# A change to a kernel

A Trainium2 kernel in Tile for eight cores. Each change is traced through the code before it is run; then its result is given, and at the end why.

## The inputs

From the reference program:

~~~python
kernel_name = 'mk_macaron_d1_jaxref_r8_ecfd3b'
~~~

The reference program's inputs, by name, type and shape, before any split over the cores:

~~~text
L0_attn_x: bfloat16 [8, 256, 128]
L0_attn_Wq: bfloat16 [512, 128]
L0_attn_Wk: bfloat16 [512, 128]
L0_attn_Wv: bfloat16 [1024, 128]
L0_attn_Wg: bfloat16 [1024, 128]
L0_attn_Wo: bfloat16 [128, 1024]
L0_attn_gn_weight: bfloat16 [1024]
L0_attn_gn_bias: bfloat16 [1024]
L0_ffn_ln1_g: bfloat16 [128]
L0_ffn_ln1_b: bfloat16 [128]
L0_ffn_w_qkv: bfloat16 [128, 384]
L0_ffn_b_qkv: bfloat16 [384]
L0_ffn_w_o: bfloat16 [128, 128]
L0_ffn_b_o: bfloat16 [128]
L0_ffn_ln2_g: bfloat16 [128]
L0_ffn_ln2_b: bfloat16 [128]
L0_ffn_gate_w: bfloat16 [128, 8]
L0_ffn_gate_b: bfloat16 [8]
L0_ffn_W1: bfloat16 [8, 128, 512]
L0_ffn_b1: bfloat16 [8, 512]
L0_ffn_W2: bfloat16 [8, 512, 128]
L0_ffn_b2: bfloat16 [8, 128]
~~~

## The kernel

This version passes the check below. Parts that the changes do not touch are left out, as marked.

~~~python
from types import SimpleNamespace
import numpy as np
import ml_dtypes
import concourse.bass as bass
import concourse.tile as tile
from concourse import mybir
F32 = mybir.dt.float32
BF = mybir.dt.bfloat16
I32 = mybir.dt.int32
AF = mybir.ActivationFunctionType
ALU = mybir.AluOpType
AX = mybir.AxisListType
EPS = 1e-5
LIMIT = 60.0
SC = 8.0 ** -0.5
CF = 0.25
KB = 1.0 / (128.0 * CF)
MESH = ("core_a", "core_b", "hbm")
def input_shard_spec():
    return {"L0_attn_x": (MESH, None, None)}
def _tables():
    p = np.arange(128)
# ... lines 23 to 37 left out
def kernel(tc, ins, outs):
    nc = tc.nc
    out = outs[0]
    I = {k.replace("L0_", ""): v for k, v in ins.items()}
    with tc.sbuf_pool(name="w", bufs=1) as W, tc.sbuf_pool(name="act", bufs=1) as P, \
# ... lines 43 to 45 left out
        def pa(dt=F32):
            cnt[0] += 1
            return PA.tile([128, 1024], dt, tag="A", name=f"pa{cnt[0]}")
        def pb(dt=F32, n=512):
            cnt[0] += 1
            return PB.tile([128, n], dt, tag="B", name=f"pb{cnt[0]}")
        def sb(shape, dt, name):
            cnt[0] += 1
            return P.tile(shape, dt, name=f"{name}_{cnt[0]}")
        def wt(shape, dt, name):
            return W.tile(shape, dt, name=name)
        with tc.manual_schedule():
            body(nc, tc, I, W, R2, RH, pa, pb, sb, wt)
            x3 = body.x3
            every = W.tile([128, 8, 2, 128], BF, name="every")
# ... lines 61 to 67 left out
def body(nc, tc, I, W, R2, RH, pa, pb, sb, wt):
    V, S, G, T = nc.vector, nc.scalar, nc.gpsimd, nc.tensor
    with tc.manual_schedule():
        S.preload_act_table_set("natural_log_exp_and_others")
        tab_d = nc.inline_tensor(_tables(), name="tab_d")
        x0 = wt([128, 2, 128], BF, "x0")
        vb = wt([128, 8], BF, "vb")
        vg = wt([8, 2, 128], BF, "vg")
# ... lines 76 to 80 left out
        wo_f = wt([128, 128], BF, "wo_f")
        gw_b = wt([128, 8], BF, "gw_b")
        gb_bc = wt([128, 8], BF, "gb_bc")
        b2r = wt([8, 128], BF, "b2r")
        nv = wt([128, 8, 128], BF, "nv")
        wqT = wt([128, 2, 2, 512], BF, "wqT")
        wgT = wt([128, 1024], BF, "wgT")
        tab = wt([128, 4, 2, 2, 256], BF, "tab")
        woT = wt([128, 8, 128], BF, "woT")
        def ld(dst, src):
            nc.sync.dma_start(out=dst, in_=src)
        def ldv(c0, name, n=1):
            nc.sync.dma_start(out=vb[:, c0:c0 + n], in_=I[name].rearrange("(c p) -> p c", p=128),
                              allow_slow_non_contiguous=True)
        def ldt(dst, name):
            nc.sync.dma_start_transpose(out=dst, in_=I[name][:, :])
        def ldw1(e, n):
            e = slice(e, e + n)
            nc.sync.dma_start(out=w1[:, e], in_=I["ffn_W1"][e].rearrange("e d f -> d e f"))
        def ldw2(e, n):
            e = slice(e, e + n)
            nc.sync.dma_start(out=w2[:, e], in_=I["ffn_W2"][e].rearrange("e (p j) d -> p e j d", j=4))
        def ldb1(e, n):
            nc.sync.dma_start(out=b1b[:, e:e + n, :].rearrange("p e f -> p (e f)"),
                              in_=I["ffn_b1"][e:e + n].rearrange("e f -> (e f)").rearrange("(o n) -> o n", o=1)
                              .to_broadcast([128, 512 * n]))
        def ldgb():
            nc.sync.dma_start(out=gb_bc[:],
                              in_=I["ffn_gate_b"].rearrange("(o d) -> o d", o=1).to_broadcast([128, 8]))
        def ldtab(ot):
            nc.sync.dma_start(out=tab[:, ot].rearrange("p b c t -> p (b c t)"), in_=tab_d[:, 1024 * ot:1024 * ot + 1024])
# ... lines 112 to 126 left out
        def c_m16():
            G.affine_select(out=m16[:], in_=ones[:, 0:16], pattern=[[-8, 16]], compare_op=ALU.is_ge, fill=0.0, base=0,
                            channel_multiplier=1)
            G.affine_select(out=m16[:], in_=m16[:], pattern=[[8, 16]], compare_op=ALU.is_ge, fill=0.0, base=7,
                            channel_multiplier=-1)
        def c_id():
            G.affine_select(out=ident[:], in_=ones[:], pattern=[[-1, 128]], compare_op=ALU.is_equal, fill=0.0, base=0,
                            channel_multiplier=1)
        def c_eps():
            V.memset(epsc[:, 0:1], EPS)
            V.memset(epsc[:, 1:2], EPS * EPS)
        def c_warm():
            V.memset(warm[:], 0.0)
# ... lines 140 to 142 left out
        def heat(n):
            if n:
                wp = pb()
                T.matmul(wp[:], lhsT=warm[:, 0:128], rhs=warm[:], start=True, stop=True)
        vc = wt([128, 7], F32, "vc")
        def col(i):
            return vc[:, i:i + 1]
        def c_vb():
            V.tensor_copy(vc[:, 0:5], vb[:, 0:5])
        def c_v9(n):
            G.memset(v9s[n][:], 1.0)
        def c_idf():
            G.tensor_copy(identf[:], ident[:])
        def c_cen():
            G.tensor_scalar_add(cen[:], ident[:], -1.0 / 128)
        def c_lc():
            G.tensor_copy(vc[:, 5:7], vb[:, 5:7])
            G.tensor_scalar_mul(bkb[:], vb[:, 6:7], KB)
            G.tensor_scalar(LC[:], cen[:], col(5), bkb[:], ALU.mult, ALU.add)
        def c_cb(i):
            c = (4, 6, 7)[i]
            G.tensor_copy(cb_[:, i, :], vb[:, c:c + 1].to_broadcast([128, 128]))
        def c_safe(n):
            G.memset(safes[n][:], 0.0)
        def c_gwg():
            G.tensor_scalar_mul(gwg[:], gw_b[:], col(5))
        def c_ebig():
            G.memset(ebig[:], 0.0)
            G.memset(ebig[:].rearrange("p h c -> p (h c)")[:, 0:1024:129], 1.0 / 128)
        def c_sel():
            G.affine_select(out=sel[:], in_=ones[:].unsqueeze(1).to_broadcast([128, 8, 128]),
                            pattern=[[-1, 8], [0, 128]], compare_op=ALU.is_equal, fill=0.0, base=0,
                            channel_multiplier=1)
        def c_cmask():
            G.affine_select(out=cmask[:], in_=ones[:], pattern=[[1, 128]], compare_op=ALU.is_ge, fill=0.0, base=0,
                            channel_multiplier=-1)
# ... lines 179 to 184 left out
        LC = wt([128, 128], BF, "LC")
# ... lines 186 to 192 left out
        def w1m(e):
            pp["w1", e] = ps = pb()
            T.matmul(ps[:], lhsT=LC[:], rhs=w1[:, e, :], start=True, stop=True)
        def w1e(e):
            V.scalar_tensor_tensor(w1a[:, e, :], b1b[:, e, :], KB, pp["w1", e][:], ALU.mult, ALU.add)
        def wocm():
            pp["woc"] = ps = pb()
            T.matmul(ps[:, 0:128], lhsT=woTf[:], rhs=cen[:], start=True, stop=True)
        def woce(eng):
            copy(eng, woc[:], pp["woc"][:, 0:128])
        def smallm():
            pp["small"] = ps = pb()
            T.matmul(ps[:, 0:128], lhsT=cb_[:, 0, :], rhs=woc[:], start=True, stop=False)
            T.matmul(ps[:, 0:128], lhsT=cb_[:, 2, :], rhs=cen[:], start=False, stop=True)
            T.matmul(ps[:, 128:256], lhsT=cb_[:, 0, :], rhs=wo_f[:], start=True, stop=False)
            T.matmul(ps[:, 128:256], lhsT=cb_[:, 2, :], rhs=ident[:], start=False, stop=True)
            T.matmul(ps[:, 256:264], lhsT=cb_[:, 1, :], rhs=gw_b[:], start=True, stop=False)
            T.matmul(ps[:, 256:264], lhsT=ident[:], rhs=gb_bc[:], start=False, stop=True)
        def smalle(eng):
            copy(eng, bobs[:], pp["small"][:, 0:264])
        wvT = wt([128, 8, 128], BF, "wvT")
        wow = wt([128, 8, 128], BF, "wow")
        wob = wt([128, 8, 128], BF, "wob")
        gnc = wt([128, 2, 8], F32, "gnc")
        def rotw(w, s, eng):
            o = wqT[:, w, 0, :].rearrange("p (b s i) -> p b s i", s=2, i=32)
            r = wqT[:, w, 1, :].rearrange("p (b s i) -> p b s i", s=2, i=32)
            copy(eng, r[:, :, s, :], o[:, :, 1 - s, :])
        def wvm(half):
            pp["wv", half] = ps = pb()
            for h in range(4):
                T.matmul(ps[:, 128 * h:128 * h + 128], lhsT=nv[:, 4 * half + h, :], rhs=cen[:], start=True, stop=True)
        def wve(half, eng):
            copy(eng, wvT[:, 4 * half:4 * half + 4, :].rearrange("p a b -> p (a b)"), pp["wv", half][:])
# ... lines 227 to 230 left out
        def gne(eng):
            copy(eng, gnc[:].rearrange("p a b -> p (a b)"), pp["gn"][:, 0:16])
        def wosc(i, k, eng):
            hs = slice(4 * k, 4 * k + 4)
            dst = (wow, wob)[i]
            eng.tensor_tensor(out=dst[:, hs], in0=woT[:, hs],
                              in1=gnc[:, i, hs].unsqueeze(2).to_broadcast([128, 4, 128]), op=ALU.mult)
# ... lines 238 to 246 left out
        def ffn(xin, n, last):
# ... lines 248 to 259 left out
            def st(a):
                stats(xin, mv, a)
            def rl2(a):
                rstd(r2[:, a:a + 1], mv[:, a, 1:2], 1.0 + EPS, epsc[:, 1:2])
            def rl1():
                rstd(r1[:], mv[:, :, 1])
            def hn(a):
                V.tensor_scalar(h[:, a, :], xin[:, a, :], mv[:, a, 0:1], r2[:, a:a + 1], ALU.subtract, ALU.mult)
            def ht(a):
                hp[a] = pb(BF, 1024)
                T.transpose(hp[a][:, 0:128], h[:, a, :], ident[:])
            def hte(a, eng):
                if eng is S:
                    S.activation(hT[:, q_(a)], hp[a][:, 0:128], AF.Identity, bias=col(1), scale=col(0))
                else:
                    V.tensor_scalar(hT[:, q_(a)], hp[a][:, 0:128], col(0), col(1), ALU.mult, ALU.add)
            def mask_q(a, eng):
                eng.tensor_tensor(out=q4[:, a], in0=M4[:], in1=qs[:, q_(a)].unsqueeze(1).to_broadcast([128, 4, 128]),
                                  op=ALU.mult)
            def qm(a):
                qp[a] = pb()
                T.matmul(qp[a][:, 0:128], lhsT=wqkv[:, 0:128], rhs=hT[:, q_(a)], start=True, stop=True)
            def km(a):
                if a == 0:
                    qp["k"] = pa()
                T.matmul(qp["k"][:, 512 * a:512 * a + 128], lhsT=wqkv[:, 128:256], rhs=hT[:, q_(a)], start=True,
                         stop=True)
            def vm(a):
                if a == 0:
                    qp["v"] = pa()
                T.matmul(qp["v"][:, 512 * a:512 * a + 128], lhsT=hT[:, q_(a)], rhs=wqkv[:, 256:384], start=True,
                         stop=True)
            def xpv(a, eng):
                eng.tensor_scalar(xp[:, a, :], xin[:, a, :], mv[:, a, 0:1], r1[:, a:a + 1], ALU.subtract, ALU.mult)
            def qe(a, eng):
                copy(eng, qs[:, q_(a)], qp[a][:, 0:128], col(2))
            def ke(a, eng):
                copy(eng, kT[:, q_(a)], qp["k"][:, 512 * a:512 * a + 128])
            def ve(a, eng):
                copy(eng, v9[:, a, :, 0:8], qp["v"][:, 512 * a:512 * a + 128].rearrange("p (h d) -> p h d", d=8))
            PT = shared["PT"]
            on = sb([128, 2, 128], BF, "on")
# ... lines 302 to 305 left out
            sps = {}
            def sc(c):
                a, hg, kt = c // 4, (c // 2) % 2, c % 2
                sps[c] = sp = pa()
                for i in range(2):
                    g = 2 * hg + i
                    ps = slice(32 * g, 32 * g + 32)
                    T.matmul(sp[:, 512 * i:512 * i + 512], lhsT=kT[ps, q_(kt)],
                             rhs=q4[ps, a].rearrange("p h q -> p (h q)"), start=True, stop=True)
            def ex(c):
                a, hg, kt = c // 4, (c // 2) % 2, c % 2
                S.activation(PT[:, kt, a, 8 * hg:8 * hg + 8, :].rearrange("p h q -> p (h q)"), sps[c][:], AF.Exp,
                             scale=SC)
            avs = {}
            def av(a, hg):
                if hg == 0:
                    avs[a] = pb()
                v = avs[a][:, 0:144].rearrange("p (h c) -> p h c", c=9)
                for i in range(8 * hg, 8 * hg + 8):
                    for kt in range(2):
                        T.matmul(v[:, i, :], lhsT=PT[:, kt, a, i, :], rhs=v9[:, kt, i, :], start=(kt == 0),
                                 stop=(kt == 1))
            def avn(a, hg):
                v = avs[a][:, 0:144].rearrange("p (h c) -> p h c", c=9)
                hs = slice(8 * hg, 8 * hg + 8)
                rc = sb([128, 8], F32, "rcf")
                V.reciprocal(rc[:], v[:, hs, 8])
                V.tensor_tensor(out=on[:, a, 64 * hg:64 * hg + 64].rearrange("p (h c) -> p h c", c=8),
                                in0=v[:, hs, 0:8], in1=rc[:].unsqueeze(2).to_broadcast([128, 8, 8]), op=ALU.mult)
            def select(a, hs):
                V.copy_predicated(on[:, a, hs], fl[:, 0:1].to_broadcast([128, hs.stop - hs.start]), safe[:, a, hs])
            bd = {}
            def bound1():
# ... lines 339 to 342 left out
                V.tensor_scalar(bd["pr"][:], ones[:], aq[:, 0:1], aq[:, 1:2], ALU.mult, ALU.mult)
            def bound2m():
                bd["bp"] = bp = pb()
                T.matmul(bp[:, 0:16], lhsT=bd["pr"][:], rhs=m16[:], start=True, stop=True)
            def bound2e():
                bm = sb([128, 1], F32, "bm")
                V.tensor_reduce(out=bm[:], in_=bd["bp"][:, 0:16], axis=AX.X, op=ALU.max)
                V.tensor_scalar(fl[:], bm[:], LIMIT / SC, None, ALU.is_gt)
            def fallback():
                rv = nc.values_load(fl[0:1, 0:1], min_val=0, max_val=1)
                with tc.If(rv != 0):
                    with tc.For_i(0, 16) as hd:
                        sp = pb()
                        tp = pb(BF, 1024)
                        km = R2.tile([128, 256], BF, name="km")
                        V.tensor_tensor(out=km[:], in0=kT[:], in1=m16[:, bass.ds(hd, 1)].to_broadcast([128, 256]),
                                        op=ALU.mult)
                        for a in range(2):
                            T.matmul(sp[:, 0:256], lhsT=qs[:, q_(a)], rhs=km[:], start=True, stop=True)
                            nm = R2.tile([128, 1], F32, name="nm")
                            V.tensor_reduce(out=nm[:], in_=sp[:, 0:256], axis=AX.X, op=ALU.max, negate=True)
                            V.tensor_scalar_mul(nm[:], nm[:], SC)
                            pe = R2.tile([128, 256], BF, name="pe")
                            S.activation(pe[:], sp[:, 0:256], AF.Exp, bias=nm[:], scale=SC)
                            for kt in range(2):
                                T.transpose(tp[:, q_(kt)], pe[:, q_(kt)], ident[:])
                            pt = R2.tile([128, 256], BF, name="pts")
                            V.tensor_copy(pt[:], tp[:, 0:256])
                            avp = sp[:, 256:265]
                            for kt in range(2):
                                T.matmul(avp, lhsT=pt[:, q_(kt)],
                                         rhs=v9[:, kt, bass.ds(hd, 1), :].rearrange("p h c -> p (h c)"),
                                         start=(kt == 0), stop=(kt == 1))
                            rc = R2.tile([128, 1], F32, name="rc")
                            V.reciprocal(rc[:], sp[:, 264:265])
                            V.tensor_scalar_mul(safe[:, a, bass.ds(hd * 8, 8)], sp[:, 256:264], rc[:])
# ... lines 379 to 381 left out
            def o_T(a):
                ops[a] = pb(BF, 1024)
                T.transpose(ops[a][:, 0:128], on[:, a, :], ident[:])
            def o_e(a, eng):
                copy(eng, oT[:, q_(a)], ops[a][:, 0:128])
            def xpc_(a, eng):
                eng.tensor_tensor(out=xpc[:, a, :], in0=xp[:, a, :], in1=bobc, op=ALU.add)
            def bx_(eng):
                eng.tensor_tensor(out=bx[:], in0=xp[:], in1=bob.unsqueeze(1).to_broadcast([128, 2, 128]), op=ALU.add)
                eng.tensor_scalar_mul(bx[:], bx[:], 0.5)
                eng.tensor_tensor(out=bx[:], in0=bx[:], in1=xin[:], op=ALU.add)
            def y_0(a):
                yT[a] = pb()
                T.matmul(yT[a][:, 0:128], lhsT=xpc[:, a, :], rhs=identf[:], start=True, stop=False)
            def y_T(a):
                T.matmul(yT[a][:, 0:128], lhsT=woc[:], rhs=oT[:, q_(a)], start=False, stop=True)
            sy, ys = {}, {}
            def sq(a, eng):
                sy[a] = sb([128, 128], BF, "sqy")
                if eng is S:
                    S.activation(sy[a][:], yT[a][:, 0:128], AF.Square)
                else:
                    ys[a] = sb([128, 128], F32, "ys")
                    V.tensor_copy(ys[a][:], yT[a][:, 0:128])
                    V.tensor_tensor(out=sy[a][:], in0=ys[a][:], in1=ys[a][:], op=ALU.mult)
            def sumsq(a):
                T.matmul(yT[a][:, 128:256], lhsT=ones[:], rhs=sy[a][:], start=True, stop=True)
            rb = {}
            def rs(a):
                rb[a] = sb([128, 128], F32, "rb")
                rstd(rb[a][:], yT[a][:, 128:256], 1.0 / 128)
            def hfe(a):
                hf[a] = sb([128, 128], F32, "hf")
                V.tensor_tensor(out=hf[a][:], in0=yT[a][:, 0:128], in1=rb[a][:], op=ALU.mult)
            def hbe(a, eng):
                hb[a] = sb([128, 128], BF, "hb")
                copy(eng, hb[a][:], hf[a][:], CF)
            lp, ew, acc = {}, {}, sb([128, 2, 128], F32, "acc")
            def gate_mm(a):
                lp[a] = pb()
                T.matmul(lp[a][:, 256:264], lhsT=hf[a][:], rhs=gwg[:], start=True, stop=True)
            gt, ge = {}, {}
            def gate1(a):
                gt[a] = sb([128, 16], F32, "lg")
                V.tensor_tensor(out=gt[a][:, 0:8], in0=lp[a][:, 256:264], in1=gbb, op=ALU.add)
                V.max(out=gt[a][:, 8:16], in_=gt[a][:, 0:8])
                ge[a] = sb([128, 10], F32, "eg")
                V.tensor_scalar(ge[a][:], gt[a][:, 0:10], gt[a][:, 8:9], None, ALU.subtract)
            def gexp(a):
                S.activation(ge[a][:], ge[a][:], AF.Exp)
            def gate2(a):
                em = sb([128, 8], F32, "em")
                V.scalar_tensor_tensor(em[:], gt[a][:, 0:8], gt[a][:, 9:10], ge[a][:, 0:8], ALU.is_ge, ALU.mult)
                den = sb([128, 1], F32, "den")
                V.tensor_scalar(den[:], ge[a][:, 9:10], 2.0, 2.0, ALU.mult, ALU.add)
                rd = sb([128, 1], F32, "rd")
                V.reciprocal(rd[:], den[:])
                ew[a] = sb([128, 8], F32, "ew")
                V.tensor_scalar_mul(ew[a][:], em[:], rd[:])
            ewT = {}
            def base1(a):
                T.transpose(lp[a][0:8, 128:256], ew[a][:], identf[:])
            def base1e(a, eng):
                ewT[a] = sb([8, 128], BF, "ewT")
                if eng is S:
                    S.mul(ewT[a][:], lp[a][0:8, 128:256], 2.0)
                else:
                    eng.tensor_scalar_mul(ewT[a][:], lp[a][0:8, 128:256], 2.0)
            def base2(a):
                T.matmul(lp[a][:, 0:128], lhsT=oT[:, q_(a)], rhs=wo_f[:], start=True, stop=False)
                T.matmul(lp[a][:, 0:128], lhsT=ewT[a][:], rhs=b2r[:], start=False, stop=True)
            def base2e(a):
                V.scalar_tensor_tensor(acc[:, a, :], lp[a][:, 0:128], 0.5, bx[:, a, :], ALU.mult, ALU.add)
            up, hid, dn = {}, {}, {}
            def up_(a, u):
                up[a, u] = p = pa()
                for i in range(2):
                    for j in range(4):
                        T.matmul(p[:, 512 * i + 128 * j:512 * i + 128 * j + 128],
                                 lhsT=w1a[:, 2 * u + i, :].rearrange("p (c j) -> p j c", j=4)[:, j, :], rhs=hb[a][:],
                                 start=True, stop=True)
                hid[a, u] = RH.tile([128, 2, 512], BF, name="hid")
            def act(a, u, split):
                hflat = hid[a, u][:].rearrange("p e f -> p (e f)")
                if split == 1:
                    S.activation(hid[a, u][:, 0, :], up[a, u][:, 0:512], AF.Relu)
                    V.tensor_scalar_max(hid[a, u][:, 1, :], up[a, u][:, 512:1024], 0.0)
                elif split == 2:
                    V.tensor_scalar_max(hflat, up[a, u][:], 0.0)
                else:
                    S.activation(hflat, up[a, u][:], AF.Relu)
            def dn_(a, u):
                dn[a, u] = p = pb()
                for i in range(2):
                    for j in range(4):
                        T.matmul(p[:, q_(i)], lhsT=hid[a, u][:, i, 128 * j:128 * j + 128], rhs=w2[:, 2 * u + i, j, :],
                                 start=(j == 0), stop=(j == 3))
            res = acc if not last else wt([128, 256], BF, "mine")
            def comb(a, e):
                dst = acc[:, a, :]
                if last and e == 7:
                    dst = res[:, q_(a)]
                V.scalar_tensor_tensor(dst, dn[a, e // 2][:, q_(e % 2)], ew[a][:, e:e + 1], acc[:, a, :], ALU.mult,
                                       ALU.add)
            def heat_in(t, a, n):
                if n:
                    p = {"av": avs, "y": yT, "g": lp}[t][a]
                    T.matmul(p[:, 264:512], lhsT=warm[:, 0:128], rhs=warm[:, 0:248], start=True, stop=True)
            return SimpleNamespace(**locals())
        def retention(x1):
# ... lines 492 to 498 left out
            ST = sb([128, 8, 3, 128], BF, "ST")
# ... lines 500 to 504 left out
            def st(a):
                stats(x1, mv, a)
            def ln(a):
                rstd(rr[:, a:a + 1], mv[:, a, 1:2])
            def hn(a):
                V.tensor_scalar(h[:, a, :], x1[:, a, :], mv[:, a, 0:1], rr[:, a:a + 1], ALU.subtract, ALU.mult)
            def ht(a):
                hp[a] = pb(BF, 1024)
                T.transpose(hp[a][:, 0:128], h[:, a, :], ident[:])
            def hte(a, eng):
                copy(eng, hT[:, a:256:2], hp[a][:, 0:128])
            tmps, rps, sps = {}, {}, {}
            def rotm(ot, w):
                rps[ot, w] = ps = pb()
                for c in range(2):
                    T.matmul(ps[:, 256 * c:256 * c + 256], lhsT=wqT[:, w, c, 128 * ot:128 * ot + 128], rhs=hT[:],
                             start=True, stop=True)
            def rotv(ot, w):
                if ot not in tmps:
                    tmps[ot] = sb([128, 2, 2, 256], BF, "rtmp")
                V.tensor_tensor(out=tmps[ot][:, w], in0=rps[ot, w][:].rearrange("p (c t) -> p c t", c=2),
                                in1=tab[:, ot, w], op=ALU.mult)
            def rota(ot, w, eng):
                eng.tensor_tensor(out=qk[:, ot, w], in0=tmps[ot][:, w, 0, :], in1=tmps[ot][:, w, 1, :], op=ALU.add)
            gps, vps = {}, {}
            def gm(i):
                gps[i] = ps = pb()
                for k in range(2):
                    T.matmul(ps[:, 256 * k:256 * k + 256], lhsT=wgT[:, 256 * i + 128 * k:256 * i + 128 * k + 128],
                             rhs=hT[:], start=True, stop=True)
            def ge(i):
                S.activation(sg[:, 2 * i:2 * i + 2, :].rearrange("p a t -> p (a t)"), gps[i][:], AF.Silu)
            def vm(c, a):
                vps[c, a] = ps = pb()
                T.matmul(ps[:], lhsT=hT[:, 128 * a:128 * a + 128],
                         rhs=wvT[:, 4 * c:4 * c + 4, :].rearrange("p a b -> p (a b)"), start=True, stop=True)
            def ve(c, a, eng):
                copy(eng, vt[:, a, 4 * c:4 * c + 4, :].rearrange("p a b -> p (a b)"), vps[c, a][:])
            def score(ot):
                ps = pa()
                for i in range(2):
                    rs_ = slice(64 * i, 64 * i + 64)
                    T.matmul(ps[:, 512 * i:512 * i + 256], lhsT=qk[rs_, ot, 1, 0:128], rhs=qk[rs_, ot, 0, :],
                             start=True, stop=True)
                for i in range(2):
                    rs_ = slice(64 * i, 64 * i + 64)
                    T.matmul(ps[:, 512 * i + 256:512 * i + 384], lhsT=qk[rs_, ot, 1, 128:256],
                             rhs=qk[rs_, ot, 0, 128:256], start=True, stop=True)
                sps[ot] = ps[:].rearrange("p (h b t) -> p h b t", h=2, b=4)
            def mask(ot, eng):
                dst = ST[:, 2 * ot:2 * ot + 2, 0:3:2, :]
                if eng is V:
                    V.tensor_tensor(out=dst, in0=sps[ot][:, :, 0:3:2, :],
                                    in1=cmask[:].unsqueeze(1).unsqueeze(1).to_broadcast([128, 2, 2, 128]), op=ALU.mult)
                else:
                    S.copy(dst, sps[ot][:, :, 0:3:2, :])
                    for i in range(2):
                        G.affine_select(out=ST[:, 2 * ot + i, 0:3:2, :], in_=ST[:, 2 * ot + i, 0:3:2, :],
                                        pattern=[[0, 2], [1, 128]], compare_op=ALU.is_ge, fill=0.0, base=0,
                                        channel_multiplier=-1)
            def offd(ot, eng):
                copy(eng, ST[:, 2 * ot:2 * ot + 2, 1, :], sps[ot][:, :, 1, :])
            ops = {}
            def outp(ot):
                ps = pb()
                for i in range(2):
                    hd = 2 * ot + i
                    T.matmul(ps[:, 256 * i:256 * i + 256], lhsT=vt[:, 0, hd, :],
                             rhs=ST[:, hd, 0:2, :].rearrange("p a t -> p (a t)"), start=True, stop=True)
                    T.matmul(ps[:, 256 * i + 128:256 * i + 256], lhsT=vt[:, 1, hd, :], rhs=ST[:, hd, 2, :],
                             start=False, stop=True, skip_group_check=True)
                ops[ot] = ps
            def square(ot):
                ps = ops[ot]
                S.activation(sqo[:, 2 * ot:2 * ot + 2, :].rearrange("p a t -> p (a t)"), ps[:], AF.Square)
            def ogm(ot):
                ps = ops[ot]
                V.tensor_tensor(out=og[:, 2 * ot:2 * ot + 2, :].rearrange("p a t -> p (a t)"), in0=ps[:],
                                in1=sg[:, 2 * ot:2 * ot + 2, :].rearrange("p a t -> p (a t)"), op=ALU.mult)
            pvs, r8s, prs = {}, {}, {}
            def var(half, k):
                if k == 0:
                    pvs[half] = pb()
                for hd in (4 * half + 2 * k, 4 * half + 2 * k + 1):
                    T.matmul(pvs[half][:, 0:256], lhsT=ebig[:, hd, :], rhs=sqo[:, hd, :], start=(hd == 4 * half),
                             stop=(hd == 4 * half + 3))
            def rnorm(half):
                lv = sb([128, 256], F32, "lv")
                S.activation(lv[:], pvs[half][:, 0:256], AF.Ln, bias=epsc[:, 0:1])
                r8s[half] = r8 = sb([128, 256], BF, "r8")
                S.activation(r8[:], lv[:], AF.Exp, scale=-0.5)
            def bcast(half):
                prs[half] = pr = pa()
                for k in range(4):
                    T.matmul(pr[:, 256 * k:256 * k + 256], lhsT=sel[:, 4 * half + k, :], rhs=r8s[half][:], start=True,
                             stop=True)
            def unorm(half, k):
                pr = prs[half]
                hs = slice(4 * half + 2 * k, 4 * half + 2 * k + 2)
                V.tensor_tensor(out=u[:, hs, :].rearrange("p a t -> p (a t)"),
                                in0=og[:, hs, :].rearrange("p a t -> p (a t)"),
                                in1=pr[:, 512 * k:512 * k + 512], op=ALU.mult)
            yp = [None, None]
            def proj(a, bias, q):
                fst = yp[a] is None
                if fst:
                    yp[a] = pb()
                srcs, wts = (sg, wob) if bias else (u, wow)
                for hd in (2 * q, 2 * q + 1):
                    T.matmul(yp[a][:, 0:128], lhsT=srcs[:, hd, a:256:2], rhs=wts[:, hd, :], start=fst,
                             stop=not bias and hd == 7)
                    fst = False
            def fin(a):
                V.tensor_add(x2[:, a, :], yp[a][:, 0:128], x1[:, a, :])
            return SimpleNamespace(**locals())
        A = ffn(x0, 0, False)
        R = retention(A.acc)
        B = ffn(R.x2, 1, True)
        body.x3 = B.res
        c_warm()
        heat(0)
        c_id()
        heat(0)
        heat(0)
        heat(0)
        heat(1)
        heat(1)
        heat(0)
        heat(0)
        ld(x0[:], I["attn_x"][0].rearrange("(p a) d -> p a d", a=2))
        heat(1)
        c_m16()
        ldv(7, "ffn_b_o")
        c_cb(2)
        c_v9(0)
        A.st(1)
        c_eps()
        A.rl2(1)
        heat(1)
        A.st(0)
        c_M4()
        A.rl2(0)
        ldv(5, "ffn_ln2_g")
        ldv(1, "ffn_ln1_b")
        ldv(2, "ffn_b_qkv", 3)
        ldv(0, "ffn_ln1_g")
        c_cb(0)
        ld(wqkv[:], I["ffn_w_qkv"][:, :])
        ldw1(0, 4)
        ldv(6, "ffn_ln2_b")
        ldb1(0, 4)
        ld(gw_b[:], I["ffn_gate_w"][:, :])
        ldt(wqT[:, 0, 0, :], "attn_Wq")
        ldgb()
        ldw1(4, 2)
        ld(wo_f[:], I["ffn_w_o"][:, :])
        ldt(woTf[:], "ffn_w_o")
        ldw2(0, 4)
        ldw1(6, 2)
        ld(nv[:], I["attn_Wv"].rearrange("(a p) i -> p a i", p=128))
        ld(b2r[:], I["ffn_b2"][:, :])
        ld(vg[:, 1, :], I["attn_gn_bias"].rearrange("(a b) -> a b", b=128))
        ldt(wgT[:], "attn_Wg")
        ldtab(1)
        ldb1(4, 2)
        ldw2(4, 4)
        ldtab(0)
        ldt(wqT[:, 1, 0, :], "attn_Wk")
        ldb1(6, 2)
        ldtab(2)
        ldt(woT[:], "attn_Wo")
        c_cen()
        c_lc()
        A.hn(0)
        A.ht(0)
        A.rl1()
        A.hn(1)
        A.ht(1)
        heat(0)
        c_vb()
        A.hte(0, V)
        A.hte(1, V)
        A.qm(0)
        A.qm(1)
        heat(1)
        A.km(0)
        A.km(1)
        A.vm(0)
        A.vm(1)
        A.ke(1, S)
        A.ke(0, S)
        A.ve(0, S)
        A.ve(1, S)
        A.xpv(1, V)
        A.qe(1, V)
        A.qe(0, V)
        A.mask_q(0, V)
        A.mask_q(1, G)
        c_v9(1)
        c_cb(1)
        c_safe(0)
        A.bound1()
        heat(1)
        A.sc(0)
        A.ex(0)
        A.sc(1)
        w1m(0)
        w1m(1)
        A.ex(1)
        A.sc(2)
        A.bound2m()
        heat(1)
        A.ex(2)
        A.xpv(0, V)
        w1e(1)
        A.sc(3)
        wocm()
        woce(S)
        A.ex(3)
        heat(1)
        A.av(0, 0)
        smallm()
        A.heat_in("av", 0, 0)
        heat(1)
        A.heat_in("av", 0, 0)
        A.sc(4)
        A.ex(4)
        A.av(0, 1)
        A.sc(5)
        A.heat_in("av", 0, 0)
        A.heat_in("av", 0, 0)
        A.bound2e()
        smalle(V)
        c_idf()
        ld(vg[:, 0, :], I["attn_gn_weight"].rearrange("(a b) -> a b", b=128))
        c_gwg()
        A.fallback()
        A.avn(0, 0)
        ldtab(3)
        heat(1)
        A.sc(6)
        A.ex(5)
        A.avn(0, 1)
        A.xpc_(0, G)
        A.bx_(G)
        A.xpc_(1, G)
        A.select(0, slice(0, 128))
        heat(1)
        A.o_T(0)
        A.o_e(0, V)
        w1e(0)
        A.sc(7)
        A.y_0(0)
        A.y_T(0)
        A.sq(0, V)
        w1m(3)
        A.av(1, 0)
        A.heat_in("av", 1, 1)
        A.heat_in("av", 1, 0)
        A.sumsq(0)
        A.heat_in("y", 0, 0)
        A.heat_in("y", 0, 0)
        w1e(3)
        A.ex(6)
        A.ex(7)
        A.rs(0)
        w1m(4)
        A.avn(1, 0)
        A.hfe(0)
        A.select(1, slice(0, 64))
        A.hbe(0, V)
        A.y_0(1)
        A.av(1, 1)
        A.heat_in("av", 1, 0)
        heat(1)
        w1e(4)
        A.up_(0, 0)
        w1m(2)
        A.avn(1, 1)
        A.select(1, slice(64, 128))
        w1e(2)
        A.o_T(1)
        A.gate_mm(0)
        A.heat_in("g", 0, 0)
        w1m(5)
        A.heat_in("g", 0, 0)
        A.o_e(1, V)
        A.gate1(0)
        A.gexp(0)
        A.y_T(1)
        A.up_(0, 1)
        A.act(0, 1, 0)
        A.act(0, 0, 0)
        w1e(5)
        A.sq(1, V)
        w1m(6)
        A.sumsq(1)
        heat(0)
        A.heat_in("av", 1, 0)
        w1m(7)
        A.up_(0, 2)
        A.rs(1)
        A.dn_(0, 1)
        w1e(6)
        A.gate2(0)
        A.heat_in("y", 1, 0)
        A.base1(0)
        A.base1e(0, S)
        w1e(7)
        A.up_(0, 3)
        A.heat_in("y", 1, 0)
        A.base2(0)
        A.hfe(1)
        A.gate_mm(1)
        A.dn_(0, 0)
        A.base2e(0)
        A.hbe(1, V)
        A.gate1(1)
        A.act(0, 3, 0)
        A.act(0, 2, 0)
        A.gexp(1)
        A.dn_(0, 3)
        A.up_(1, 0)
        A.act(1, 0, 0)
        A.comb(0, 0)
        A.comb(0, 1)
        A.comb(0, 2)
        A.comb(0, 3)
        A.heat_in("g", 1, 0)
        A.dn_(0, 2)
        A.heat_in("g", 1, 0)
        A.up_(1, 1)
        gnm()
        A.act(1, 1, 0)
        A.gate2(1)
        A.comb(0, 4)
        A.base1(1)
        A.up_(1, 2)
        A.base1e(1, S)
        gne(S)
        A.dn_(1, 0)
        A.base2(1)
        A.up_(1, 3)
        A.act(1, 2, 0)
        A.dn_(1, 1)
        A.dn_(1, 2)
        heat(0)
        wvm(0)
        A.comb(0, 5)
        A.comb(0, 6)
        A.comb(0, 7)
        R.st(0)
        A.base2e(1)
        wosc(1, 1, G)
        wosc(1, 0, G)
        rotw(1, 1, G)
        rotw(0, 0, G)
        c_safe(1)
        rotw(1, 0, G)
        c_cmask()
        wosc(0, 0, G)
        wosc(0, 1, G)
        A.comb(1, 0)
        rotw(0, 1, V)
        A.act(1, 3, 0)
        A.comb(1, 1)
        A.comb(1, 2)
        A.comb(1, 3)
        R.ln(0)
        A.comb(1, 4)
        A.comb(1, 5)
        R.hn(0)
        wvm(1)
        A.dn_(1, 3)
        A.comb(1, 6)
        A.comb(1, 7)
        R.st(1)
        R.ht(0)
        R.ln(1)
        wve(1, V)
        R.hn(1)
        heat(0)
        R.ht(1)
        heat(1)
        wve(0, S)
        R.hte(1, S)
        heat(1)
        R.hte(0, V)
        R.rotm(0, 1)
        R.rotv(0, 1)
        R.rotm(1, 1)
        R.rotm(0, 0)
        R.gm(2)
        R.rota(0, 1, V)
        R.rotv(0, 0)
        R.rota(0, 0, G)
        R.gm(0)
        S.preload_act_table_set("silu_and_others")
        R.ge(2)
        R.ge(0)
        R.rotm(1, 0)
        R.rotm(2, 0)
        R.gm(1)
        R.ge(1)
        R.vm(0, 0)
        R.score(0)
        R.ve(0, 0, S)
        R.rotv(1, 1)
        R.rotv(1, 0)
        R.rota(1, 1, G)
        R.rota(1, 0, G)
        c_ebig()
        R.gm(3)
        R.rotm(2, 1)
        R.vm(0, 1)
        R.ge(3)
        R.ve(0, 1, S)
        R.rotv(2, 0)
        R.mask(0, V)
        R.rota(2, 0, V)
        R.offd(0, V)
        R.rotv(2, 1)
        R.score(1)
        R.offd(1, S)
        S.preload_act_table_set("natural_log_exp_and_others")
        R.rota(2, 1, G)
        R.rotm(3, 1)
        R.vm(1, 0)
        R.outp(0)
        R.ve(1, 0, S)
        R.rotm(3, 0)
        R.vm(1, 1)
        R.rotv(3, 1)
        R.mask(1, V)
        R.rotv(3, 0)
        R.rota(3, 0, G)
        c_sel()
        R.score(2)
        R.square(0)
        R.ve(1, 1, S)
        R.outp(1)
        R.mask(2, V)
        R.offd(2, V)
        R.ogm(0)
        R.var(0, 0)
        R.outp(2)
        R.square(1)
        R.var(0, 1)
        R.rnorm(0)
        R.rota(3, 1, V)
        R.score(3)
        R.mask(3, V)
        R.ogm(1)
        R.proj(0, 1, 0)
        R.proj(0, 1, 1)
        R.proj(0, 1, 2)
        R.bcast(0)
        R.offd(3, S)
        R.square(2)
        R.outp(3)
        R.square(3)
        R.var(1, 0)
        R.var(1, 1)
        R.rnorm(1)
        R.proj(0, 1, 3)
        R.unorm(0, 0)
        R.ogm(3)
        R.unorm(0, 1)
        R.ogm(2)
        R.bcast(1)
        R.unorm(1, 0)
        R.unorm(1, 1)
        R.proj(1, 1, 0)
        R.proj(1, 1, 1)
        R.proj(1, 1, 2)
        R.proj(1, 1, 3)
        R.proj(1, 0, 0)
        R.proj(1, 0, 1)
        R.proj(0, 0, 0)
        R.proj(0, 0, 1)
        heat(1)
        R.proj(1, 0, 2)
        R.proj(0, 0, 2)
        R.proj(0, 0, 3)
        R.proj(1, 0, 3)
        R.fin(0)
        R.fin(1)
        B.st(0)
        B.rl2(0)
        B.st(1)
        B.rl2(1)
        B.rl1()
        B.hn(0)
        B.ht(0)
        B.hn(1)
        B.hte(0, V)
        B.ht(1)
        B.hte(1, V)
        B.km(0)
        B.qm(0)
        heat(0)
        B.km(1)
        B.qm(1)
        B.vm(0)
        B.vm(1)
        B.ke(1, S)
        B.ke(0, S)
        B.ve(0, S)
        B.ve(1, S)
        B.qe(1, S)
        B.mask_q(1, G)
        B.qe(0, V)
        B.mask_q(0, V)
        B.sc(0)
        B.ex(0)
        B.sc(1)
        heat(1)
        B.ex(1)
        B.bound1()
        B.bound2m()
        B.sc(2)
        B.ex(2)
        B.sc(3)
        B.av(0, 0)
        B.ex(3)
        B.heat_in("av", 0, 0)
        B.heat_in("av", 0, 0)
        B.sc(4)
        B.avn(0, 0)
        B.bound2e()
        B.heat_in("av", 0, 0)
        B.av(0, 1)
        B.xpv(0, G)
        B.xpc_(0, V)
        B.ex(4)
        B.fallback()
        B.avn(0, 1)
        B.select(0, slice(0, 128))
        B.sc(6)
        B.heat_in("av", 0, 0)
        B.heat_in("av", 0, 0)
        B.sc(5)
        B.ex(6)
        B.ex(5)
        B.o_T(0)
        B.y_0(0)
        B.heat_in("av", 0, 0)
        B.o_e(0, V)
        B.y_T(0)
        B.xpv(1, V)
        B.sq(0, V)
        B.sumsq(0)
        B.av(1, 0)
        B.heat_in("av", 1, 0)
        B.heat_in("y", 0, 0)
        B.heat_in("y", 0, 0)
        B.rs(0)
        B.hfe(0)
        B.hbe(0, V)
        B.heat_in("y", 0, 0)
        B.sc(7)
        B.xpc_(1, V)
        B.avn(1, 0)
        B.ex(7)
        B.gate_mm(0)
        B.heat_in("g", 0, 0)
        B.heat_in("av", 1, 0)
        B.heat_in("av", 1, 0)
        B.up_(0, 0)
        B.gate1(0)
        B.gexp(0)
        B.act(0, 0, 0)
        B.av(1, 1)
        B.heat_in("av", 1, 0)
        B.heat_in("g", 0, 0)
        B.heat_in("g", 0, 0)
        B.heat_in("av", 1, 0)
        B.heat_in("av", 1, 0)
        B.up_(0, 1)
        B.act(0, 1, 0)
        B.select(1, slice(0, 64))
        B.bx_(G)
        B.y_0(1)
        B.avn(1, 1)
        B.select(1, slice(64, 128))
        B.o_T(1)
        B.up_(0, 2)
        B.o_e(1, S)
        B.gate2(0)
        B.y_T(1)
        B.dn_(0, 0)
        B.act(0, 2, 0)
        B.sq(1, V)
        B.base1(0)
        B.sumsq(1)
        B.base1e(0, V)
        B.rs(1)
        B.hfe(1)
        B.up_(0, 3)
        B.base2(0)
        B.gate_mm(1)
        B.heat_in("g", 1, 0)
        B.heat_in("g", 1, 0)
        B.dn_(0, 1)
        B.act(0, 3, 0)
        B.base2e(0)
        B.hbe(1, V)
        B.up_(1, 0)
        B.comb(0, 0)
        B.comb(0, 1)
        B.gate1(1)
        B.gexp(1)
        B.act(1, 0, 0)
        B.comb(0, 2)
        B.comb(0, 3)
        B.gate2(1)
        B.up_(1, 1)
        B.heat_in("y", 1, 0)
        B.dn_(0, 2)
        B.dn_(0, 3)
        B.up_(1, 3)
        B.heat_in("g", 1, 0)
        B.act(1, 1, 0)
        B.act(1, 3, 0)
        B.base1(1)
        B.comb(0, 4)
        B.base1e(1, V)
        B.comb(0, 5)
        B.dn_(1, 0)
        B.base2(1)
        B.comb(0, 6)
        B.up_(1, 2)
        B.act(1, 2, 0)
        B.heat_in("y", 1, 0)
        B.heat_in("y", 1, 0)
        B.dn_(1, 1)
        B.dn_(1, 3)
        B.dn_(1, 2)
        B.base2e(1)
        B.comb(1, 0)
        heat(0)
        heat(1)
        B.comb(0, 7)
        B.comb(1, 1)
        B.comb(1, 2)
        B.comb(1, 3)
        B.comb(1, 4)
        B.comb(1, 5)
        B.comb(1, 6)
        B.comb(1, 7)
        heat(1)
        heat(1)
        heat(1)
        heat(1)
~~~

## The check

Each version is built for the chip and then run in the instruction-level simulator with its race detector on. The run must end, and the outputs must be finite and agree with the reference within bounds. A version can fail by a data race, a semaphore race, a deadlock, NaN or inf, wrong values, a read of memory that it has not written, or a refusal by the build. The simulator fills memory that was never written with NaN and refuses most reads of bytes that still belong to an earlier tile. Tile gives a tile its slot at its first write; tiles of one tag take their slots in the order in which the code first writes them, while other ready work may be reordered; a deadlock over slots is found when the kernel is built.

## Change 1, to the kernel above

~~~diff
--- before.py
+++ after.py
@@ -621,32 +621,34 @@
         R = retention(A.acc)
         B = ffn(R.x2, 1, True)
         body.x3 = B.res
+        c_v9(0)
         c_warm()
         heat(0)
+        heat(0)
+        heat(1)
+        heat(1)
         c_id()
-        heat(0)
-        heat(0)
-        heat(0)
-        heat(1)
-        heat(1)
-        heat(0)
-        heat(0)
+        c_cen()
+        heat(1)
+        heat(1)
+        heat(1)
         ld(x0[:], I["attn_x"][0].rearrange("(p a) d -> p a d", a=2))
         heat(1)
+        heat(1)
+        heat(1)
+        heat(0)
+        heat(0)
         c_m16()
-        ldv(7, "ffn_b_o")
-        c_cb(2)
-        c_v9(0)
         A.st(1)
         c_eps()
         A.rl2(1)
-        heat(1)
         A.st(0)
         c_M4()
         A.rl2(0)
         ldv(5, "ffn_ln2_g")
         ldv(1, "ffn_ln1_b")
         ldv(2, "ffn_b_qkv", 3)
+        ldv(7, "ffn_b_o")
         ldv(0, "ffn_ln1_g")
         c_cb(0)
         ld(wqkv[:], I["ffn_w_qkv"][:, :])
@@ -655,40 +657,39 @@
         ldb1(0, 4)
         ld(gw_b[:], I["ffn_gate_w"][:, :])
         ldt(wqT[:, 0, 0, :], "attn_Wq")
+        ld(wo_f[:], I["ffn_w_o"][:, :])
         ldgb()
-        ldw1(4, 2)
-        ld(wo_f[:], I["ffn_w_o"][:, :])
         ldt(woTf[:], "ffn_w_o")
         ldw2(0, 4)
+        ld(nv[:], I["attn_Wv"].rearrange("(a p) i -> p a i", p=128))
+        ldw1(4, 2)
+        ld(b2r[:], I["ffn_b2"][:, :])
         ldw1(6, 2)
-        ld(nv[:], I["attn_Wv"].rearrange("(a p) i -> p a i", p=128))
-        ld(b2r[:], I["ffn_b2"][:, :])
+        ldt(wgT[:], "attn_Wg")
+        ldb1(4, 2)
         ld(vg[:, 1, :], I["attn_gn_bias"].rearrange("(a b) -> a b", b=128))
-        ldt(wgT[:], "attn_Wg")
         ldtab(1)
-        ldb1(4, 2)
-        ldw2(4, 4)
         ldtab(0)
         ldt(wqT[:, 1, 0, :], "attn_Wk")
+        ldw2(4, 4)
         ldb1(6, 2)
+        ldt(woT[:], "attn_Wo")
+        ld(vg[:, 0, :], I["attn_gn_weight"].rearrange("(a b) -> a b", b=128))
         ldtab(2)
-        ldt(woT[:], "attn_Wo")
-        c_cen()
         c_lc()
+        A.rl1()
+        A.hn(1)
         A.hn(0)
         A.ht(0)
-        A.rl1()
-        A.hn(1)
         A.ht(1)
-        heat(0)
         c_vb()
         A.hte(0, V)
         A.hte(1, V)
         A.qm(0)
-        A.qm(1)
-        heat(1)
         A.km(0)
         A.km(1)
+        A.qm(1)
+        heat(1)
         A.vm(0)
         A.vm(1)
         A.ke(1, S)
@@ -700,61 +701,61 @@
         A.qe(0, V)
         A.mask_q(0, V)
         A.mask_q(1, G)
+        c_cb(2)
         c_v9(1)
+        c_idf()
         c_cb(1)
         c_safe(0)
         A.bound1()
-        heat(1)
         A.sc(0)
+        heat(1)
         A.ex(0)
         A.sc(1)
+        A.bound2m()
         w1m(0)
         w1m(1)
         A.ex(1)
         A.sc(2)
-        A.bound2m()
         heat(1)
         A.ex(2)
-        A.xpv(0, V)
         w1e(1)
         A.sc(3)
         wocm()
         woce(S)
         A.ex(3)
         heat(1)
+        heat(1)
         A.av(0, 0)
+        A.heat_in("av", 0, 0)
+        A.heat_in("av", 0, 0)
         smallm()
-        A.heat_in("av", 0, 0)
-        heat(1)
-        A.heat_in("av", 0, 0)
         A.sc(4)
         A.ex(4)
         A.av(0, 1)
         A.sc(5)
+        A.bound2e()
+        A.xpv(0, V)
+        c_gwg()
+        smalle(V)
+        A.fallback()
         A.heat_in("av", 0, 0)
         A.heat_in("av", 0, 0)
-        A.bound2e()
-        smalle(V)
-        c_idf()
-        ld(vg[:, 0, :], I["attn_gn_weight"].rearrange("(a b) -> a b", b=128))
-        c_gwg()
-        A.fallback()
         A.avn(0, 0)
+        A.avn(0, 1)
+        A.select(0, slice(0, 128))
         ldtab(3)
+        heat(0)
         heat(1)
         A.sc(6)
         A.ex(5)
-        A.avn(0, 1)
         A.xpc_(0, G)
         A.bx_(G)
         A.xpc_(1, G)
-        A.select(0, slice(0, 128))
-        heat(1)
         A.o_T(0)
+        w1e(0)
         A.o_e(0, V)
-        w1e(0)
+        A.y_0(0)
         A.sc(7)
-        A.y_0(0)
         A.y_T(0)
         A.sq(0, V)
         w1m(3)
@@ -783,24 +784,23 @@
         A.avn(1, 1)
         A.select(1, slice(64, 128))
         w1e(2)
+        A.gate_mm(0)
         A.o_T(1)
-        A.gate_mm(0)
-        A.heat_in("g", 0, 0)
         w1m(5)
-        A.heat_in("g", 0, 0)
         A.o_e(1, V)
         A.gate1(0)
         A.gexp(0)
         A.y_T(1)
+        heat(0)
         A.up_(0, 1)
         A.act(0, 1, 0)
         A.act(0, 0, 0)
+        A.sq(1, V)
         w1e(5)
-        A.sq(1, V)
         w1m(6)
         A.sumsq(1)
-        heat(0)
-        A.heat_in("av", 1, 0)
+        A.heat_in("g", 0, 0)
+        A.heat_in("g", 0, 1)
         w1m(7)
         A.up_(0, 2)
         A.rs(1)
@@ -808,6 +808,7 @@
         w1e(6)
         A.gate2(0)
         A.heat_in("y", 1, 0)
+        A.heat_in("av", 1, 0)
         A.base1(0)
         A.base1e(0, S)
         w1e(7)
@@ -817,8 +818,8 @@
         A.hfe(1)
         A.gate_mm(1)
         A.dn_(0, 0)
+        A.hbe(1, V)
         A.base2e(0)
-        A.hbe(1, V)
         A.gate1(1)
         A.act(0, 3, 0)
         A.act(0, 2, 0)
@@ -837,7 +838,6 @@
         gnm()
         A.act(1, 1, 0)
         A.gate2(1)
-        A.comb(0, 4)
         A.base1(1)
         A.up_(1, 2)
         A.base1e(1, S)
@@ -847,57 +847,58 @@
         A.up_(1, 3)
         A.act(1, 2, 0)
         A.dn_(1, 1)
-        A.dn_(1, 2)
-        heat(0)
-        wvm(0)
+        A.comb(0, 4)
         A.comb(0, 5)
         A.comb(0, 6)
         A.comb(0, 7)
         R.st(0)
         A.base2e(1)
+        A.comb(1, 0)
+        A.comb(1, 1)
+        rotw(1, 1, G)
+        c_ebig()
+        rotw(0, 0, G)
         wosc(1, 1, G)
-        wosc(1, 0, G)
-        rotw(1, 1, G)
-        rotw(0, 0, G)
         c_safe(1)
-        rotw(1, 0, G)
-        c_cmask()
         wosc(0, 0, G)
         wosc(0, 1, G)
-        A.comb(1, 0)
+        rotw(1, 0, G)
+        wosc(1, 0, G)
         rotw(0, 1, V)
+        R.ln(0)
         A.act(1, 3, 0)
-        A.comb(1, 1)
         A.comb(1, 2)
         A.comb(1, 3)
-        R.ln(0)
+        wvm(1)
+        A.dn_(1, 2)
         A.comb(1, 4)
         A.comb(1, 5)
-        R.hn(0)
-        wvm(1)
+        heat(0)
+        wvm(0)
         A.dn_(1, 3)
         A.comb(1, 6)
+        R.hn(0)
         A.comb(1, 7)
         R.st(1)
         R.ht(0)
+        wve(1, V)
+        heat(1)
+        wve(0, S)
         R.ln(1)
-        wve(1, V)
         R.hn(1)
-        heat(0)
         R.ht(1)
-        heat(1)
-        wve(0, S)
         R.hte(1, S)
         heat(1)
         R.hte(0, V)
         R.rotm(0, 1)
         R.rotv(0, 1)
+        R.rota(0, 1, V)
+        R.gm(2)
         R.rotm(1, 1)
         R.rotm(0, 0)
-        R.gm(2)
-        R.rota(0, 1, V)
         R.rotv(0, 0)
         R.rota(0, 0, G)
+        c_cmask()
         R.gm(0)
         S.preload_act_table_set("silu_and_others")
         R.ge(2)
@@ -905,46 +906,45 @@
         R.rotm(1, 0)
         R.rotm(2, 0)
         R.gm(1)
-        R.ge(1)
         R.vm(0, 0)
         R.score(0)
         R.ve(0, 0, S)
+        R.ge(1)
         R.rotv(1, 1)
         R.rotv(1, 0)
         R.rota(1, 1, G)
         R.rota(1, 0, G)
-        c_ebig()
         R.gm(3)
         R.rotm(2, 1)
+        R.rotm(3, 1)
         R.vm(0, 1)
         R.ge(3)
         R.ve(0, 1, S)
         R.rotv(2, 0)
         R.mask(0, V)
         R.rota(2, 0, V)
+        R.rotv(2, 1)
         R.offd(0, V)
-        R.rotv(2, 1)
         R.score(1)
         R.offd(1, S)
         S.preload_act_table_set("natural_log_exp_and_others")
         R.rota(2, 1, G)
-        R.rotm(3, 1)
+        R.vm(1, 1)
         R.vm(1, 0)
         R.outp(0)
         R.ve(1, 0, S)
         R.rotm(3, 0)
-        R.vm(1, 1)
         R.rotv(3, 1)
         R.mask(1, V)
         R.rotv(3, 0)
+        c_sel()
         R.rota(3, 0, G)
-        c_sel()
         R.score(2)
         R.square(0)
         R.ve(1, 1, S)
         R.outp(1)
+        R.offd(2, V)
         R.mask(2, V)
-        R.offd(2, V)
         R.ogm(0)
         R.var(0, 0)
         R.outp(2)
@@ -953,8 +953,8 @@
         R.rnorm(0)
         R.rota(3, 1, V)
         R.score(3)
+        R.ogm(1)
         R.mask(3, V)
-        R.ogm(1)
         R.proj(0, 1, 0)
         R.proj(0, 1, 1)
         R.proj(0, 1, 2)
@@ -966,26 +966,26 @@
         R.var(1, 0)
         R.var(1, 1)
         R.rnorm(1)
-        R.proj(0, 1, 3)
         R.unorm(0, 0)
         R.ogm(3)
         R.unorm(0, 1)
+        R.bcast(1)
         R.ogm(2)
-        R.bcast(1)
         R.unorm(1, 0)
-        R.unorm(1, 1)
         R.proj(1, 1, 0)
+        R.proj(0, 1, 3)
         R.proj(1, 1, 1)
         R.proj(1, 1, 2)
         R.proj(1, 1, 3)
         R.proj(1, 0, 0)
         R.proj(1, 0, 1)
+        R.proj(1, 0, 2)
         R.proj(0, 0, 0)
         R.proj(0, 0, 1)
-        heat(1)
-        R.proj(1, 0, 2)
         R.proj(0, 0, 2)
+        R.unorm(1, 1)
         R.proj(0, 0, 3)
+        heat(0)
         R.proj(1, 0, 3)
         R.fin(0)
         R.fin(1)
@@ -1002,13 +1002,12 @@
         B.hte(1, V)
         B.km(0)
         B.qm(0)
-        heat(0)
         B.km(1)
         B.qm(1)
         B.vm(0)
         B.vm(1)
+        B.ke(0, S)
         B.ke(1, S)
-        B.ke(0, S)
         B.ve(0, S)
         B.ve(1, S)
         B.qe(1, S)
@@ -1027,62 +1026,60 @@
         B.sc(3)
         B.av(0, 0)
         B.ex(3)
+        B.sc(4)
         B.heat_in("av", 0, 0)
         B.heat_in("av", 0, 0)
-        B.sc(4)
         B.avn(0, 0)
         B.bound2e()
         B.heat_in("av", 0, 0)
         B.av(0, 1)
         B.xpv(0, G)
-        B.xpc_(0, V)
+        B.xpc_(0, G)
         B.ex(4)
         B.fallback()
         B.avn(0, 1)
         B.select(0, slice(0, 128))
+        B.heat_in("av", 0, 0)
         B.sc(6)
-        B.heat_in("av", 0, 0)
-        B.heat_in("av", 0, 0)
         B.sc(5)
         B.ex(6)
         B.ex(5)
         B.o_T(0)
+        B.heat_in("av", 0, 0)
         B.y_0(0)
-        B.heat_in("av", 0, 0)
         B.o_e(0, V)
         B.y_T(0)
-        B.xpv(1, V)
         B.sq(0, V)
         B.sumsq(0)
+        B.heat_in("av", 0, 0)
+        B.xpv(1, V)
         B.av(1, 0)
-        B.heat_in("av", 1, 0)
         B.heat_in("y", 0, 0)
         B.heat_in("y", 0, 0)
+        B.heat_in("av", 1, 0)
         B.rs(0)
         B.hfe(0)
         B.hbe(0, V)
-        B.heat_in("y", 0, 0)
         B.sc(7)
         B.xpc_(1, V)
         B.avn(1, 0)
         B.ex(7)
         B.gate_mm(0)
         B.heat_in("g", 0, 0)
+        B.up_(0, 0)
         B.heat_in("av", 1, 0)
-        B.heat_in("av", 1, 0)
-        B.up_(0, 0)
+        B.select(1, slice(0, 64))
         B.gate1(0)
         B.gexp(0)
         B.act(0, 0, 0)
+        B.heat_in("av", 1, 0)
+        B.heat_in("g", 0, 0)
         B.av(1, 1)
         B.heat_in("av", 1, 0)
         B.heat_in("g", 0, 0)
-        B.heat_in("g", 0, 0)
-        B.heat_in("av", 1, 0)
-        B.heat_in("av", 1, 0)
+        B.heat_in("y", 0, 0)
         B.up_(0, 1)
         B.act(0, 1, 0)
-        B.select(1, slice(0, 64))
         B.bx_(G)
         B.y_0(1)
         B.avn(1, 1)
@@ -1092,6 +1089,8 @@
         B.o_e(1, S)
         B.gate2(0)
         B.y_T(1)
+        B.heat_in("av", 1, 0)
+        B.heat_in("av", 1, 0)
         B.dn_(0, 0)
         B.act(0, 2, 0)
         B.sq(1, V)
@@ -1099,31 +1098,32 @@
         B.sumsq(1)
         B.base1e(0, V)
         B.rs(1)
+        B.base2(0)
+        B.base2e(0)
         B.hfe(1)
         B.up_(0, 3)
-        B.base2(0)
+        B.dn_(0, 1)
         B.gate_mm(1)
         B.heat_in("g", 1, 0)
         B.heat_in("g", 1, 0)
-        B.dn_(0, 1)
         B.act(0, 3, 0)
-        B.base2e(0)
         B.hbe(1, V)
         B.up_(1, 0)
         B.comb(0, 0)
         B.comb(0, 1)
+        B.act(1, 0, 0)
         B.gate1(1)
+        B.comb(0, 2)
         B.gexp(1)
-        B.act(1, 0, 0)
-        B.comb(0, 2)
         B.comb(0, 3)
         B.gate2(1)
-        B.up_(1, 1)
-        B.heat_in("y", 1, 0)
         B.dn_(0, 2)
         B.dn_(0, 3)
+        B.up_(1, 1)
         B.up_(1, 3)
         B.heat_in("g", 1, 0)
+        B.heat_in("y", 1, 0)
+        B.heat_in("y", 1, 0)
         B.act(1, 1, 0)
         B.act(1, 3, 0)
         B.base1(1)
@@ -1136,23 +1136,23 @@
         B.up_(1, 2)
         B.act(1, 2, 0)
         B.heat_in("y", 1, 0)
-        B.heat_in("y", 1, 0)
         B.dn_(1, 1)
+        heat(0)
         B.dn_(1, 3)
+        heat(0)
         B.dn_(1, 2)
         B.base2e(1)
         B.comb(1, 0)
-        heat(0)
-        heat(1)
-        B.comb(0, 7)
         B.comb(1, 1)
         B.comb(1, 2)
         B.comb(1, 3)
+        B.comb(0, 7)
         B.comb(1, 4)
         B.comb(1, 5)
         B.comb(1, 6)
         B.comb(1, 7)
-        heat(1)
-        heat(1)
-        heat(1)
-        heat(1)
+        heat(0)
+        heat(1)
+        heat(0)
+        heat(0)
+        heat(0)
~~~

### Trace

1. Hunks in order.
   - Prologue: `c_v9(0)` and `c_cen()` go earlier, heats are re-dealt, `ldv(7…)`, `c_cb(2)` go later.
   - DMA list: order changes on the sync queue; `ld(vg[:, 0, :]…)` comes earlier.
   - A attention: `rl1`, `qm(1)`, `bound2m`, `xpv(0)`, `c_idf`, `c_gwg`, `avn(0,1)`, `select(0)` move (tags A, B).
   - A feed-forward: `heat_in("g", 0, 1)` now writes columns 264:512 of `lp[0]`; `comb(0,4)`, `dn_(1,2)`, `wvm` move.
   - Retention: `ge(1)`, `rotm(3,1)`, `vm(1,1)`, `bcast(1)`, `unorm(1,1)`, `proj` move; `c_ebig`, `c_cmask`, `c_sel` shift.
   - B: `xpc_(0)` goes from V to G; `base2(0)`, `dn_`, `comb(0,7)`, `select` move; trailing heats change.

2. Constants. `c_cen` reads `ident`, written by `c_id` directly above. `c_cb(2)` reads `vb` column 7; `ldv(7…)` is earlier, and the first reader of `cb_[:, 2, :]` is `smallm`, later. `c_lc` follows `c_cen` and the loads of columns 5 and 6. `c_idf` still precedes `y_0(0)`, and `c_gwg` follows `c_lc`, which writes `vc[:, 5:7]`. Where `ones` is filled is not shown, but `c_warm` still precedes `c_id`.

3. Loads. Every old `ld`, `ldt`, `ldw`, `ldb1`, `ldtab` reappears: W1 as 0:4, 4:6, 6:8; W2 as 0:4, 4:8; tables 1, 0, 2, 3. All precede their readers in the text. Transposes stay on one issuing engine, so no second transposing stream arises.

4. Does `heat_in("g", 0, 1)` destroy something in `lp[0]`? `gate_mm(0)` closed its group in 256:264 with stop. By the Trainium skill, a starting matmul clears written-bits across the bank but leaves data outside its output. `gate1` reads 256:264 intact; `base1` and `base2` come later and start afresh. `warm[:, 0:248]` matches 248 columns. The bank conflict with `gate1` is ordered by Tile's bank tracking.

5. Tag B slots; the pool lines are not printed. With two-bank A tiles in two slots, four B slots would remain of eight banks. Take four as the hard case. After `bound2m`, `w1m(0)`, `w1m(1)`: bp, w0, w1 live, and the heat is fourth. At `smallm`: bp, w0, avs0, small make four. `bound2e` and `smalle` free two before `fallback` takes two. Those reads need no later B tile.

6. A feed-forward. At `dn_(1,0)`: lp1, dn02, dn03 plus dn10. `dn_(1,1)` is fifth; V's `comb(0,4)`, `comb(0,5)` free dn02 using already written data. Later wv1, dn12, wv0, dn13: `comb(1,4)`, `comb(1,5)` need only dn12, so nothing circles back. `comb(1,0)` follows `base2e(1)` and `gate2(1)`; `R.st(0)` follows all of `comb(0,…)`.

7. Retention. At `vm(0,0)`, r11, r10, r20, g1 are live, and `ge(1)` is now behind `ve(0,0,S)`, which depends on `vm(0,0)`. Does that close a cycle? V's `rotv(1,1)` depends only on r11, `tab`, and frees a slot; no. At `vm(0,1)`: r20, g3, r21, r31 live; `ge(3)` precedes `ve(0,1)` on S and frees g3. Later r31, v11, o0, r30 fit once `ve(1,0)` frees v10. Both early Silu calls stay between the table preloads.

8. Retention data. `unorm(1,0)` reads heads 4 and 5 after `ogm(2)`; `unorm(1,1)` reads 6 and 7 after `ogm(3)`. First trip: `proj(1,0,0)` reads heads 0, 1 from `unorm(0,0)`. Middle: `proj(1,0,2)` reads 4, 5. Last: `proj(0,0,3)` and `proj(1,0,3)` read 6, 7, both after `unorm(1,1)`. Each `yp` starts once, stops at head 7 last. All eight bias calls remain. `c_cmask` precedes `mask(0)`; `c_sel` precedes `bcast(0)`; `c_ebig` precedes `var`.

9. B. `xpc_` on G reads SBUF `xp` and `bobc`, taken as a slice of `bobs`; A already runs it on G. `select(1, slice(0, 64))` follows `avn(1,0)`. `base2(0)` follows `base1e(0)`, and `base2e(0)` follows `bx_`.

10. B tail. Live at `dn_(1,3)`: lp1, dn03, dn10, dn11. `base2e(1)` frees lp1, as `base2(1)` is earlier on TensorE. `dn_(1,2)` then gets dn10 via `comb(1,0)`, `comb(1,1)`. The delayed `comb(0,7)` frees dn03 before `comb(1,4)` and nothing needs it sooner. At most three `hid` tiles live, the same peak as in the old B order.

11. Riskiest spots: `vm(0,0)` with `ge(1)` behind `ve(0,0,S)`, closed by `R.rotv(1,1)`; and the real write in `heat_in`, closed by `p[:, 264:512]`. No failing path was found; a pass is expected.

Verdict before the run: it passes the check (chance of passing: 88 in 100).

### Result

The version passed the check.

## Why change 1 passed

A near version deadlocked:

~~~text
concourse.bass_interp.DeadlockException: Deadlock detected!
Tile pb82_435 (needed by I-422, BassTileConditionalBlock from kernel.py::353) is waiting for a slot of tag 'B' of pool 'pb' (bufs=4); only 3 of that tag's slots are held (by pb68_329, pb77_354, pb78_371), but this control-flow block can't start until as many are free as its body uses.
If the tiles on a line above must be live at the same time, raise bufs= for their tag or give some of them another tag.
Core 0, ins I-469, InstTensorCopy from kernel.py::183 deadlocked waiting for instruction I-422, BassTileConditionalBlock from kernel.py::353 to start in instruction I-469
[cut]
~~~

From that version to this one (the hunks that bear on the fault; 31 others are left out):

~~~diff
--- before.py
+++ after.py
@@ -734,12 +736,12 @@
         A.bound2e()
         A.xpv(0, V)
-        c_idf()
-        ld(vg[:, 0, :], I["attn_gn_weight"].rearrange("(a b) -> a b", b=128))
         c_gwg()
+        smalle(V)
         A.fallback()
-        smalle(V)
         A.heat_in("av", 0, 0)
         A.heat_in("av", 0, 0)
         A.avn(0, 0)
+        A.avn(0, 1)
+        A.select(0, slice(0, 128))
         ldtab(3)
         heat(0)
~~~

The place most easily broken is the slot count of tag B at `A.fallback()`. In the near version `A.fallback()` stood before `smalle(V)`; in this one `smalle(V)` comes first.

The message gives bufs=4, three slots held by pb68, pb77 and pb78, and pb82 waiting. The near version's other hunks are left out, so its names cannot be counted forward from the printed lines; they are matched backward. With the calls from `A.av(0, 0)` to `A.bound2e()` in the order of this version, and pb82 as the `sp` of `fallback`, `bm` and the two `A.sc` calls take 81 to 79, `smallm()` has 78 and `A.av(0, 0)` 77. That leaves pb68 for `w1m(0)`, the other B tile whose read stands after the block. Its body takes two B tiles, `sp` and `tp`.

The rule comes from the message: the control-flow block cannot start until as many slots are free as its body uses. One was free. The slot of `smallm` is released only after the copy in `smalle`, and the message shows a tensor copy, I-469 (its line 183 is not printed), waiting for the block itself, I-422. pb68 and pb77 are read by `w1e(0)` and `A.avn`, which also stand after the block.

With `smalle(V)` first, only `w1m(0)` and the `avs` tile are held, and `A.bound2e()` has already released `bd["bp"]`. Two slots are free, exactly what the block needs. The kernel before the change had the same protecting order.

On a chip. No chip run of this version is shown, and a pass in the simulator leaves that open.

The trace in hindsight. Step 5 decided it: "bound2e and smalle free two before `fallback` takes two" is the exact margin. Step 5 took four B slots as a hard case because the pool lines are left out; the near version's message confirms bufs=4. Its two A slots stay unprinted. Step 9 rested on left-out lines for `bobc`, and the `ones` fill in step 2 is likewise not shown; the pass settles both for the simulator. Step 11 named `vm(0,0)` and the write in `heat_in` as the riskiest spots, where the slot margin at `fallback` was the one a near version broke; the new order in `vm(0,0)` also held.

To carry over. When reads that release slots are moved around a Tile `If` or loop under `tc.manual_schedule()`, count the slots of each tag still held at its start: where its body, as here, uses only new tiles of a tag and no more of them than `bufs`, free slots must cover all of them, and a release placed after the block on one of its engines cannot help.
